# A change to a kernel

A Trainium2 kernel in raw Bass. Each change is traced through the code before it is run; then its result is given, and at the end why.

## The reference

~~~python
import numpy as np
import jax
import jax.numpy as jnp
def _softmax(x, axis=-1):
    return jax.nn.softmax(x, axis=axis)
def _gelu(x):
    return jax.nn.gelu(x, approximate=True)
def _silu(x):
    return jax.nn.silu(x)
def _sigmoid(x):
    return jax.nn.sigmoid(x)
def _layernorm(x, axis=-1, eps=1e-05):
    m = jnp.mean(x, axis=axis, keepdims=True)
    v = jnp.var(x, axis=axis, keepdims=True)
    return (x - m) / jnp.sqrt(v + eps)
def _scatter_add(tgt, idx, src, axis=0):
    return tgt.at[idx].add(src)
def _segment_sum(src, seg, n):
    return jax.ops.segment_sum(src, seg, n)
kernel_name = 'mk_adj_resnorm_d1_adj_r2_dffa20'
def setup_inputs(seed: int=0):
    np.random.seed(seed)
    _w = jnp.asarray
    def _rec_inputs():
        import jax
        import jax.numpy as jnp
        _gk = jax.random.key(seed)
        x = -0.0002928 + 1 * jax.random.normal(jax.random.fold_in(_gk, 1), (8192, 128), jnp.float32)
        _w = (1.0 + jnp.arange(8192, dtype=jnp.float32)) ** (-0.5)
        _w = _w / _w.mean()
        _pij = jnp.clip(0.000976562 * _w[:, None] * _w[None, :], 0.0, 1.0)
        _a = jax.random.uniform(jax.random.fold_in(_gk, 2), (8192, 8192)) < _pij
        _a = jnp.logical_or(_a, jnp.eye(8192, dtype=bool))
        _af = _a.astype(jnp.float32)
        _af = _af * jax.random.uniform(jax.random.fold_in(_gk, 3), (8192, 8192), jnp.float32, 0.05, 6.10351e-05)
        adj = _af
        return (x, adj)
    x, adj = _rec_inputs()
    def _L0_gnn_setup():
        import jax, jax.numpy as jnp
        import numpy as np
        N_NODES = 8192
        D_FEAT = 128
        key = jax.random.key(seed)
        k1, k2, k3, k4 = jax.random.split(key, 4)
        X = jax.random.normal(k1, (N_NODES, D_FEAT), dtype=jnp.float32)
        A_hat = jax.random.uniform(k2, (N_NODES, N_NODES), dtype=jnp.float32) / N_NODES
        w = jax.random.uniform(k3, (N_NODES,), dtype=jnp.float32)
        W_agg = jax.random.normal(k4, (D_FEAT, D_FEAT), dtype=jnp.float32) / np.sqrt(D_FEAT)
        return {'X': X, 'A_hat': A_hat, 'w': w, 'W_agg': W_agg}
    _L0_gnn_all = _L0_gnn_setup()
    _L0_gnn_in = {k: v for k, v in _L0_gnn_all.items() if k in ('w', 'W_agg')}
    del _L0_gnn_all
    return {'x': x, 'adj': adj, 'L0_gnn_w': _L0_gnn_in['w'], 'L0_gnn_W_agg': _L0_gnn_in['W_agg']}
def reference(x, adj, L0_gnn_w, L0_gnn_W_agg):
    import jax
    import jax.numpy as jnp
    def _L0_gnn_ref(X, A_hat, w, W_agg):
        import jax, jax.numpy as jnp
        import numpy as np
        N_NODES = 8192
        D_FEAT = 128
        agg = jnp.matmul(jnp.matmul(A_hat, X), W_agg)
        agg = jax.nn.relu(agg)
        s = jax.nn.sigmoid(w)[:, None]
        return s * agg + (1.0 - s) * X
    x = _layernorm(x + _L0_gnn_ref(x, adj, L0_gnn_w, L0_gnn_W_agg), axis=-1)
    return x
_drawn_inputs = setup_inputs
def setup_inputs(seed=0):
    import zlib
    import numpy as np
    out = dict(_drawn_inputs(seed))
    spreads = {}
    factors = {}
    for name, (base, spread) in spreads.items():
        noise = np.random.default_rng([zlib.crc32(name.encode()), seed]).standard_normal(out[name].shape)
        drawn = base * np.exp(spread * noise) if base else spread * noise
        out[name] = jnp.asarray(drawn.astype(out[name].dtype))
    for name, factor in factors.items():
        out[name] = (out[name] * factor).astype(out[name].dtype)
    return out
~~~

## The kernel

This version passes the check below. Lines that stand in the diff are not repeated here, as marked.

~~~python
from contextlib import ExitStack
import concourse.bass as bass
from concourse import mybir
F32 = mybir.dt.float32
F32R = mybir.dt.float32r
ALU = mybir.AluOpType
ACT = mybir.ActivationFunctionType
P = 128
# ... lines 9 to 32 stand in the diff
        def psum(name, shape):
            return ctx.enter_context(nc.psum_tensor(name, shape, F32))
        def semaphore(name):
            return ctx.enter_context(nc.semaphore(name))
# ... lines 37 to 54 stand in the diff
        square_gap = sbuf("square_gap", [P, TILES])
        deviation = sbuf("deviation", [P, TILES])
        variance = sbuf("variance", [P, TILES])
        eps = sbuf("eps", [P, 1])
        std = sbuf("std", [P, TILES])
# ... lines 60 to 72 stand in the diff
        low_ready = semaphore("low_ready")
        group_used = semaphore("group_used")
        y_copied = semaphore("y_copied")
        agg_ready = semaphore("agg_ready")
# ... lines 77 to 340 stand in the diff
    }
# ... lines 342 to 348 stand in the diff
~~~

## The check

Each version is built for the chip and then run in the instruction-level simulator with its race detector on. The run must end, and the outputs must be finite and agree with the reference within bounds. A version can fail by a data race, a semaphore race, a deadlock, NaN or inf, wrong values, a read of memory that it has not written, or a refusal by the build. The simulator fills memory that was never written with NaN and refuses most reads of bytes that still belong to an earlier tile. The race detector takes semaphore waits and drains, with what follows from them, as order. Queue order serves between TensorE's matmuls and transposes, except in the row-tile case below; on another engine it does not order a compute instruction's write after an earlier compute instruction's read, whatever the distance. It also counts as data races, when nothing orders them, two engines on one PSUM bank and 32-partition quadrant, reads included; two matmuls from different row tiles of one tiling mode into one bank and quadrant; and two Pool instructions in which different Q7 cores both read or both write the same 16 partitions, the cores being counted from each operand's start partition. A wait on an engine's compute instruction covers its earlier compute instructions. Most reads of SBUF or PSUM bytes last written under another tensor's name are refused, padding included.

## Change 1, to the kernel above

~~~diff
--- before.py
+++ after.py
@@ -9,24 +9,34 @@
 NODES = 8192
 D = 128
 EPS = 1e-5
-BLOCK = 1024
+BLOCK = 512
 BLOCKS = NODES // BLOCK
+LAST = BLOCKS - 1
 TILES = BLOCK // P
-BANK = 512
-HALVES = BLOCK // BANK
 CHUNKS = NODES // P
-GROUP_CHUNKS = 2
+GROUP_CHUNKS = 4
 GROUP = GROUP_CHUNKS * BLOCK
 GROUPS = CHUNKS // GROUP_CHUNKS
 RING = 4
 ROUNDS = GROUPS // RING
-X_PIECES = 4
-X_CHUNKS = CHUNKS // X_PIECES
-X_PIECE = X_CHUNKS * D
-X_RING = 2
-X_LOAD_AT = [0, 2, 6, 14]
-X_SPLIT_AT = [0, 4, 12, 20]
-def build(nc, adj_groups, x_chunks, x_rows, gate_w, w_agg, out_rows):
+ROUND_CHUNKS = RING * GROUP_CHUNKS
+EDGE = 2
+assert BLOCKS % 2 == 0 and GROUPS % RING == 0
+X_LOADS = [(0, 8, 0), (8, 16, 1), (16, 32, 3), (32, 48, 6), (48, 64, 9)]
+X_SPLITS = [(0, 2, 0), (2, 8, 1), (8, 16, 2), (16, 32, 3), (32, 48, 6), (48, 64, 10)]
+COPY_AT = RING
+PRODUCT_AT = RING
+GATE_AT = 2 * RING
+MIX_AT = 2 * RING + 1
+ROOT_AT = 3 * RING - 1
+INVERT_AT = 3 * RING
+NORMALIZE_AT = 3 * RING + 2
+STORE_AT = 3 * RING + 3
+def load_of(chunk_end):
+    return next(n for n, (_, end, _) in enumerate(X_LOADS) if end >= chunk_end)
+def pieces_ahead_of(group, pieces):
+    return [n for n, (_, _, ahead_of) in enumerate(pieces) if ahead_of == group]
+def build(nc, adj_groups, x_rows, gate_w, w_agg, out_rows):
     with ExitStack() as ctx:
         def sbuf(name, shape, dtype=F32):
             return ctx.enter_context(nc.sbuf_tensor(name, shape, dtype))
@@ -37,18 +47,15 @@
         adj_raw = sbuf("adj_raw", [P, RING, GROUP])
         adj_high = sbuf("adj_high", [P, RING, GROUP], F32R)
         adj_low = sbuf("adj_low", [P, RING, GROUP], F32R)
-        x_raw = sbuf("x_raw", [P, X_RING, X_PIECE])
-        x_high = sbuf("x_high", [P, CHUNKS * D], F32R)
-        x_low = sbuf("x_low", [P, CHUNKS * D], F32R)
+        x_all = sbuf("x_all", [P, CHUNKS, D])
+        x_high = sbuf("x_high", [P, CHUNKS, D], F32R)
+        x_low = sbuf("x_low", [P, CHUNKS, D], F32R)
         weights = sbuf("weights", [D, D])
         gate_logits = sbuf("gate_logits", [P, BLOCKS, TILES])
         gate = sbuf("gate", [P, BLOCKS, TILES])
         keep = sbuf("keep", [P, BLOCKS, TILES])
         y_t = sbuf("y_t", [D, TILES, P])
         rows = sbuf("rows", [P, TILES, D])
-        gated = sbuf("gated", [P, TILES, D])
-        mixed = sbuf("mixed", [P, TILES, D])
-        normed = sbuf("normed", [P, TILES, D])
         stats = sbuf("stats", [P, TILES, 6])
         mean_sum = sbuf("mean_sum", [P, TILES])
         mean_gap = sbuf("mean_gap", [P, TILES])
@@ -60,13 +67,19 @@
         var_eps = sbuf("var_eps", [P, TILES])
         guess = sbuf("guess", [P, TILES])
         square = sbuf("square", [P, TILES])
+        product = sbuf("product", [P, TILES])
         factor = sbuf("factor", [P, TILES])
         rstd = sbuf("rstd", [P, TILES])
         shift = sbuf("shift", [P, TILES])
-        y_acc = psum("y_acc", [D, 2, HALVES, BANK])
+        y_acc = psum("y_acc", [D, 2, BLOCK])
         agg = psum("agg", [P, TILES, D])
         adj_landed = [semaphore(f"adj_landed{s}") for s in range(RING)]
-        x_landed = [semaphore(f"x_landed{s}") for s in range(X_RING)]
+        first_piece_landed = semaphore("first_piece_landed")
+        last_piece_landed = semaphore("last_piece_landed")
+        x_landed = [semaphore(f"x_landed{n}") for n in range(len(X_LOADS))]
+        weights_landed = semaphore("weights_landed")
+        logits_landed = semaphore("logits_landed")
+        out_stored = semaphore("out_stored")
         x_high_ready = semaphore("x_high_ready")
         x_low_ready = semaphore("x_low_ready")
         high_ready = semaphore("high_ready")
@@ -77,264 +90,303 @@
         gated_ready = semaphore("gated_ready")
         mixed_ready = semaphore("mixed_ready")
         stats_ready = semaphore("stats_ready")
-        merge_step = semaphore("merge_step")
         variance_ready = semaphore("variance_ready")
         std_ready = semaphore("std_ready")
-        rstd_step = semaphore("rstd_step")
         rstd_ready = semaphore("rstd_ready")
         normed_ready = semaphore("normed_ready")
-        weights_landed = semaphore("weights_landed")
-        logits_landed = semaphore("logits_landed")
-        rows_landed = semaphore("rows_landed")
+        last_y_copied = semaphore("last_y_copied")
+        last_normed_ready = semaphore("last_normed_ready")
+        merge_step = semaphore("merge_step")
+        invert_step = semaphore("invert_step")
         gate_ready = semaphore("gate_ready")
         keep_ready = semaphore("keep_ready")
         eps_ready = semaphore("eps_ready")
-        out_stored = semaphore("out_stored")
         block = ctx.enter_context(nc.Block())
         @block.sync
         def _(sp):
-            def load_group(round_, slot, first_round):
-                if not first_round:
-                    sp.wait_ge(low_ready, RING * (round_ - 1) + slot + 1)
+            def free_slot(round_, slot):
+                sp.wait_ge(low_ready, ROUND_CHUNKS * (round_ - 1) + GROUP_CHUNKS * (slot + 1))
+            def load_group(round_, slot):
                 sp.dma_start(adj_raw[:, slot, :], adj_groups[round_ * RING + slot])\
                   .then_inc(adj_landed[slot], 16)
-            for r in range(ROUNDS):
+            def load_pieces(group, slot, first_landed):
+                cut = EDGE * BLOCK
+                sp.dma_start(adj_raw[:, slot, 0:cut], adj_groups[group, :, 0:cut])\
+                  .then_inc(first_landed, 16)
+                sp.dma_start(adj_raw[:, slot, cut:GROUP], adj_groups[group, :, cut:GROUP])\
+                  .then_inc(adj_landed[slot], 16)
+            for g in range(GROUPS):
+                for n in pieces_ahead_of(g, X_LOADS):
+                    c0, c1, _ = X_LOADS[n]
+                    sp.dma_start(
+                        x_all[:, c0:c1, :].rearrange("p (b t) d -> p b (t d)", t=TILES),
+                        x_rows[c0 // TILES:c1 // TILES].rearrange("b p n -> p b n"))\
+                      .then_inc(x_landed[n], 16)
+                if g == 0:
+                    load_pieces(0, 0, first_piece_landed)
+                    continue
+                if g >= RING:
+                    free_slot(g // RING, g % RING)
+                load_group(g // RING, g % RING)
+            end = BLOCKS * ROUNDS - 1
+            with sp.Fori(ROUNDS, end) as r:
                 for s in range(RING):
-                    if r * RING + s in X_LOAD_AT:
-                        piece = X_LOAD_AT.index(r * RING + s)
-                        if piece >= X_RING:
-                            sp.wait_ge(x_low_ready, piece - X_RING + 1)
-                        sp.dma_start(x_raw[:, piece % X_RING, :],
-                                     x_chunks[:, piece * X_PIECE:(piece + 1) * X_PIECE])\
-                          .then_inc(x_landed[piece % X_RING], 16)
-                    load_group(r, s, r == 0)
-            with sp.Fori(ROUNDS, BLOCKS * ROUNDS) as r:
-                for s in range(RING):
-                    load_group(r, s, False)
-        @block.gpsimd
-        def _(pool):
-            pool.dma_start(gate_logits[:, :, :], gate_w).then_inc(logits_landed, 16)
-            pool.dma_start(weights[:, :], w_agg).then_inc(weights_landed, 16)
-            pool.dma_start(rows[:, :, :], x_rows[0]).then_inc(rows_landed, 16)
-            def store(b):
-                pool.wait_ge(normed_ready, b + 1)
-                pool.dma_start(out_rows[b], normed[:, :, :]).then_inc(out_stored, 16)
-            with pool.Fori(0, BLOCKS - 1) as b:
-                pool.wait_ge(mixed_ready, b + 1)
-                pool.dma_start(rows[:, :, :], x_rows[b + 1]).then_inc(rows_landed, 16)
-                store(b)
-            store(BLOCKS - 1)
-            pool.wait_ge(out_stored, 16 * BLOCKS)
+                    free_slot(r, s)
+                    load_group(r, s)
+            for s in range(RING - 1):
+                free_slot(end, s)
+                load_group(end, s)
+            free_slot(end, RING - 1)
+            load_pieces(BLOCKS * GROUPS - 1, RING - 1, last_piece_landed)
+            sp.wait_ge(normed_ready, BLOCKS)
+            sp.wait_ge(last_normed_ready, 1)
+            sp.dma_start(out_rows[LAST], rows[:, :, :].rearrange("p t d -> p (t d)")).then_inc(out_stored, 16)
+            sp.wait_ge(out_stored, 16 * BLOCKS)
         @block.scalar
         def _(act):
-            def split_high(round_, slot, first_round):
-                act.wait_ge(adj_landed[slot], 16 * (round_ + 1))
-                if not first_round:
+            def split_high(slot, first, end):
+                part = slice(first * BLOCK, end * BLOCK)
+                nc.scalar.activation(adj_high[:, slot, part], adj_raw[:, slot, part], ACT.Copy)\
+                  .then_inc(high_ready, end - first)
+            def split_group(b, g, has_before, in_pieces=False, lands=None):
+                slot = g % RING
+                round_ = b * ROUNDS + g // RING
+                if lands is not None:
+                    act.wait_ge(lands, 16)
+                else:
+                    act.wait_ge(adj_landed[slot], 16 * (round_ + 1))
+                if has_before:
                     act.wait_ge(group_used, RING * (round_ - 1) + slot + 1)
-                nc.scalar.activation(adj_high[:, slot, :], adj_raw[:, slot, :], ACT.Copy)\
-                  .then_inc(high_ready, 1)
-            def split_x_high(piece):
-                act.wait_ge(x_landed[piece % X_RING], 16 * (piece // X_RING + 1))
-                nc.scalar.activation(x_high[:, piece * X_PIECE:(piece + 1) * X_PIECE],
-                                     x_raw[:, piece % X_RING, :], ACT.Copy)\
+                split_high(slot, 0, EDGE if in_pieces else GROUP_CHUNKS)
+                if in_pieces:
+                    if lands is not None:
+                        act.wait_ge(adj_landed[slot], 16 * (round_ + 1))
+                    split_high(slot, EDGE, GROUP_CHUNKS)
+            def split_x_high(n):
+                c0, c1, _ = X_SPLITS[n]
+                act.wait_ge(x_landed[load_of(c1)], 16)
+                nc.scalar.activation(x_high[:, c0:c1, :], x_all[:, c0:c1, :], ACT.Copy)\
                   .then_inc(x_high_ready, 1)
-            def stream(first, end):
-                with act.Fori(first, end) as r:
-                    for s in range(RING):
-                        split_high(r, s, False)
-            def copy_y(b, parity):
+            def copy_y(b, parity, tiles):
                 act.wait_ge(group_used, GROUPS * (b + 1))
-                nc.scalar.activation(y_t[:, :, :].rearrange("d t p -> d (t p)"),
-                                     y_acc[:, parity, :, :].rearrange("d h n -> d (h n)"),
-                                     ACT.Copy).then_inc(y_copied, 1)
-            def gate_agg(b, first_block):
-                act.wait_ge(agg_ready, b + 1)
+                nc.scalar.activation(y_t[:, 0:tiles, :].rearrange("d t p -> d (t p)"),
+                                     y_acc[:, parity, 0:tiles * P], ACT.Copy)\
+                  .then_inc(y_copied, 1)
+            def gate_agg(b, first_block, tile_by_tile=False):
                 if not first_block:
-                    act.wait_ge(mixed_ready, b)
+                    act.wait_ge(out_stored, 16 * b)
+                if not tile_by_tile:
+                    act.wait_ge(agg_ready, TILES * (b + 1))
                 for t in range(TILES):
-                    last = nc.scalar.activation(gated[:, t, :], agg[:, t, :], ACT.Relu,
-                                                scale=gate_of(b, t))
-                last.then_inc(gated_ready, 1)
-            def gate_of(b, t):
-                return gate[:, b, t:t + 1]
+                    if tile_by_tile:
+                        act.wait_ge(agg_ready, TILES * b + t + 1)
+                    nc.scalar.activation(rows[:, t, :], agg[:, t, :], ACT.Relu,
+                                         scale=gate[:, b, t:t + 1]).then_inc(gated_ready, 1)
             def root(b):
                 act.wait_ge(variance_ready, b + 1)
                 nc.scalar.activation(std[:, :], variance[:, :], ACT.Sqrt, bias=eps[:, 0:1])\
                   .then_inc(std_ready, 1)
-            def normalize(b, first_block):
+            def normalize(b, tiles):
                 act.wait_ge(rstd_ready, b + 1)
-                if not first_block:
-                    act.wait_ge(out_stored, 16 * b)
-                for t in range(TILES):
-                    last = nc.scalar.activation(normed[:, t, :], mixed[:, t, :], ACT.Identity,
+                for t in range(tiles):
+                    last = nc.scalar.activation(rows[:, t, :], rows[:, t, :], ACT.Identity,
                                                 scale=rstd[:, t:t + 1], bias=shift[:, t:t + 1])
                 last.then_inc(normed_ready, 1)
-            act.wait_ge(logits_landed, 16)
-            nc.scalar.activation(gate[:, :, :], gate_logits[:, :, :], ACT.Sigmoid)\
-              .then_inc(gate_ready, 1)
-            for r in range(ROUNDS):
-                for s in range(RING):
-                    if r * RING + s in X_SPLIT_AT:
-                        split_x_high(X_SPLIT_AT.index(r * RING + s))
-                    split_high(r, s, r == 0)
+            def store(b):
+                act.wait_ge(normed_ready, b + 1)
+                act.dma_start(out_rows[b], rows[:, :, :].rearrange("p t d -> p (t d)")).then_inc(out_stored, 16)
+            def stream_block(b, parity, first_block):
+                for g in range(GROUPS):
+                    if g == COPY_AT:
+                        copy_y(b - 1, 1 - parity, TILES)
+                    if g == GATE_AT:
+                        gate_agg(b - 1, first_block)
+                    if g == ROOT_AT:
+                        root(b - 1)
+                    if g == NORMALIZE_AT:
+                        normalize(b - 1, TILES)
+                    if g == STORE_AT:
+                        store(b - 1)
+                    ends = b is LAST and g >= GROUPS - RING
+                    split_group(b, g, True, in_pieces=ends,
+                                lands=last_piece_landed if ends and g == GROUPS - 1 else None)
+            act.dma_start(gate_logits[:, :, :], gate_w).then_inc(logits_landed, 16)
+            act.dma_start(weights[:, :], w_agg).then_inc(weights_landed, 16)
+            for g in range(GROUPS):
+                for n in pieces_ahead_of(g, X_SPLITS):
+                    split_x_high(n)
+                split_group(0, g, g >= RING, in_pieces=g == 0,
+                            lands=first_piece_landed if g == 0 else None)
+                if g == RING:
+                    act.wait_ge(logits_landed, 16)
+                    nc.scalar.activation(gate[:, :, :], gate_logits[:, :, :], ACT.Sigmoid)\
+                      .then_inc(gate_ready, 1)
             act.wait_ge(eps_ready, 1)
             act.wait_ge(gate_ready, 1)
-            def stream_block(b, parity, first_block):
-                r0 = b * ROUNDS
-                stream(r0, r0 + 1)
-                copy_y(b - 1, parity)
-                stream(r0 + 1, r0 + 3)
-                gate_agg(b - 1, first_block)
-                stream(r0 + 3, r0 + 5)
-                root(b - 1)
-                stream(r0 + 5, r0 + 7)
-                normalize(b - 1, first_block)
-                stream(r0 + 7, r0 + 8)
-            stream_block(1, 0, True)
-            with act.Fori(1, BLOCKS // 2) as pair:
-                stream_block(2 * pair, 1, False)
-                stream_block(2 * pair + 1, 0, False)
-            copy_y(BLOCKS - 1, 1)
-            gate_agg(BLOCKS - 1, False)
-            root(BLOCKS - 1)
-            normalize(BLOCKS - 1, False)
+            stream_block(1, 1, True)
+            with act.Fori(1, BLOCKS // 2 - 1) as pair:
+                stream_block(2 * pair, 0, False)
+                stream_block(2 * pair + 1, 1, False)
+            stream_block(LAST - 1, 0, False)
+            stream_block(LAST, 1, False)
+            copy_y(LAST, 1, TILES // 2)
+            gate_agg(LAST, False, tile_by_tile=True)
+            root(LAST)
+            normalize(LAST, TILES // 2)
         @block.vector
         def _(dve):
-            def split_low(round_, slot):
-                dve.wait_ge(high_ready, RING * round_ + slot + 1)
-                nc.vector.tensor_tensor(adj_low[:, slot, :], adj_raw[:, slot, :],
-                                        adj_high[:, slot, :].bitcast(F32), ALU.subtract)\
-                  .then_inc(low_ready, 1)
-            def split_x_low(piece):
-                dve.wait_ge(x_high_ready, piece + 1)
-                part = slice(piece * X_PIECE, (piece + 1) * X_PIECE)
-                nc.vector.tensor_tensor(x_low[:, part], x_raw[:, piece % X_RING, :],
-                                        x_high[:, part].bitcast(F32), ALU.subtract)\
+            def split_low(b, g, first, end):
+                dve.wait_ge(high_ready, CHUNKS * b + GROUP_CHUNKS * g + end)
+                slot = g % RING
+                part = slice(first * BLOCK, end * BLOCK)
+                nc.vector.tensor_tensor(adj_low[:, slot, part], adj_raw[:, slot, part],
+                                        adj_high[:, slot, part].bitcast(F32), ALU.subtract)\
+                  .then_inc(low_ready, end - first)
+            def split_group(b, g, in_pieces=False):
+                if in_pieces:
+                    split_low(b, g, 0, EDGE)
+                    split_low(b, g, EDGE, GROUP_CHUNKS)
+                else:
+                    split_low(b, g, 0, GROUP_CHUNKS)
+            def split_x_low(n):
+                c0, c1, _ = X_SPLITS[n]
+                dve.wait_ge(x_high_ready, n + 1)
+                nc.vector.tensor_tensor(x_low[:, c0:c1, :], x_all[:, c0:c1, :],
+                                        x_high[:, c0:c1, :].bitcast(F32), ALU.subtract)\
                   .then_inc(x_low_ready, 1)
-            def stream(first, end):
-                with dve.Fori(first, end) as r:
-                    for s in range(RING):
-                        split_low(r, s)
-            def mix(b, first_block):
-                dve.wait_ge(gated_ready, b + 1)
-                dve.wait_ge(rows_landed, 16 * (b + 1))
-                if not first_block:
-                    dve.wait_ge(normed_ready, b)
+            def mix(b, tile_by_tile=False):
+                if not tile_by_tile:
+                    dve.wait_ge(gated_ready, TILES * (b + 1))
                 for t in range(TILES):
-                    last = nc.vector.scalar_tensor_tensor(mixed[:, t, :], rows[:, t, :],
-                                                          keep[:, b, t:t + 1], gated[:, t, :],
-                                                          ALU.mult, ALU.add)
+                    if tile_by_tile:
+                        dve.wait_ge(gated_ready, TILES * b + t + 1)
+                    last = nc.vector.scalar_tensor_tensor(
+                        rows[:, t, :], x_all[:, b * TILES + t, :], keep[:, b, t:t + 1],
+                        rows[:, t, :], ALU.mult, ALU.add)
                 last.then_inc(mixed_ready, 1)
                 dve.wait_ge(mixed_ready, b + 1)
                 for t in range(TILES):
-                    last = nc.vector.bn_stats(stats[:, t, :], mixed[:, t, :])
+                    last = nc.vector.bn_stats(stats[:, t, :], rows[:, t, :])
                 last.then_inc(stats_ready, 1)
                 dve.wait_ge(stats_ready, b + 1)
                 even_mean, even_dev = stats[:, :, 1], stats[:, :, 2]
                 odd_mean, odd_dev = stats[:, :, 4], stats[:, :, 5]
+                MERGE_STEPS = 2
+                nc.vector.tensor_tensor(mean_gap[:, :], even_mean, odd_mean, ALU.subtract)
                 nc.vector.tensor_tensor(mean_sum[:, :], even_mean, odd_mean, ALU.add)
-                nc.vector.tensor_tensor(mean_gap[:, :], even_mean, odd_mean, ALU.subtract)
                 nc.vector.tensor_tensor(deviation[:, :], even_dev, odd_dev, ALU.add)\
                   .then_inc(merge_step, 1)
-                dve.wait_ge(merge_step, 2 * b + 1)
+                dve.wait_ge(merge_step, MERGE_STEPS * b + 1)
                 nc.vector.scalar_tensor_tensor(square_gap[:, :], mean_gap[:, :], 0.25,
                                                mean_gap[:, :], ALU.mult, ALU.mult)\
                   .then_inc(merge_step, 1)
-                dve.wait_ge(merge_step, 2 * b + 2)
+                dve.wait_ge(merge_step, MERGE_STEPS * b + 2)
                 nc.vector.scalar_tensor_tensor(variance[:, :], deviation[:, :], 1.0 / D,
                                                square_gap[:, :], ALU.mult, ALU.add)\
                   .then_inc(variance_ready, 1)
             def invert(b):
-                def step(instruction, n):
-                    instruction.then_inc(rstd_step, 1)
-                    dve.wait_ge(rstd_step, RSTD_STEPS * b + n)
-                RSTD_STEPS = 5
+                INVERT_STEPS = 5
                 dve.wait_ge(std_ready, b + 1)
                 nc.vector.tensor_scalar(var_eps[:, :], variance[:, :], EPS, None, ALU.add)
-                step(nc.vector.reciprocal(guess[:, :], std[:, :]), 1)
-                step(nc.vector.tensor_tensor(square[:, :], guess[:, :], guess[:, :], ALU.mult), 2)
-                step(nc.vector.tensor_tensor(factor[:, :], square[:, :], var_eps[:, :],
-                                             ALU.mult), 3)
-                step(nc.vector.tensor_scalar(factor[:, :], factor[:, :], -0.5, 1.5,
-                                             ALU.mult, ALU.add), 4)
-                step(nc.vector.tensor_tensor(rstd[:, :], guess[:, :], factor[:, :], ALU.mult), 5)
+                nc.vector.reciprocal(guess[:, :], std[:, :]).then_inc(invert_step, 1)
+                dve.wait_ge(invert_step, INVERT_STEPS * b + 1)
+                nc.vector.tensor_tensor(square[:, :], guess[:, :], guess[:, :], ALU.mult)\
+                  .then_inc(invert_step, 1)
+                dve.wait_ge(invert_step, INVERT_STEPS * b + 2)
+                nc.vector.tensor_tensor(product[:, :], square[:, :], var_eps[:, :], ALU.mult)\
+                  .then_inc(invert_step, 1)
+                dve.wait_ge(invert_step, INVERT_STEPS * b + 3)
+                nc.vector.tensor_scalar(factor[:, :], product[:, :], -0.5, 1.5,
+                                        ALU.mult, ALU.add).then_inc(invert_step, 1)
+                dve.wait_ge(invert_step, INVERT_STEPS * b + 4)
+                nc.vector.tensor_tensor(rstd[:, :], guess[:, :], factor[:, :], ALU.mult)\
+                  .then_inc(invert_step, 1)
+                dve.wait_ge(invert_step, INVERT_STEPS * b + 5)
                 nc.vector.scalar_tensor_tensor(shift[:, :], mean_sum[:, :], -0.5, rstd[:, :],
                                                ALU.mult, ALU.mult).then_inc(rstd_ready, 1)
+            def stream_block(b):
+                for g in range(GROUPS):
+                    if g == MIX_AT:
+                        mix(b - 1)
+                    if g == INVERT_AT:
+                        invert(b - 1)
+                    split_group(b, g, in_pieces=b is LAST and g >= GROUPS - RING)
             nc.vector.memset(eps[:, :], EPS).then_inc(eps_ready, 1)
+            for g in range(GROUPS):
+                for n in pieces_ahead_of(g, X_SPLITS):
+                    split_x_low(n)
+                split_group(0, g, in_pieces=g == 0)
             dve.wait_ge(gate_ready, 1)
-            nc.vector.tensor_scalar(keep[:, :, :], gate[:, :, :], -1.0, 2.0, ALU.mult, ALU.add)\
-              .then_inc(keep_ready, 1)
-            for r in range(ROUNDS):
-                for s in range(RING):
-                    if r * RING + s in X_SPLIT_AT:
-                        split_x_low(X_SPLIT_AT.index(r * RING + s))
-                    split_low(r, s)
+            nc.vector.tensor_scalar(keep[:, :, :], gate[:, :, :], -1.0, 2.0,
+                                    ALU.mult, ALU.add).then_inc(keep_ready, 1)
             dve.wait_ge(keep_ready, 1)
-            def stream_block(b, first_block):
-                r0 = b * ROUNDS
-                stream(r0, r0 + 4)
-                mix(b - 1, first_block)
-                stream(r0 + 4, r0 + 6)
-                invert(b - 1)
-                stream(r0 + 6, r0 + 8)
-            stream_block(1, True)
-            with dve.Fori(2, BLOCKS) as b:
-                stream_block(b, False)
-            mix(BLOCKS - 1, False)
-            invert(BLOCKS - 1)
+            with dve.Fori(1, LAST) as b:
+                stream_block(b)
+            stream_block(LAST)
+            half = TILES // 2
+            dve.wait_ge(group_used, GROUPS * BLOCKS)
+            nc.vector.tensor_copy(y_t[:, half:TILES, :].rearrange("d t p -> d (t p)"),
+                                  y_acc[:, LAST % 2, half * P:BLOCK]).then_inc(last_y_copied, 1)
+            mix(LAST, tile_by_tile=True)
+            invert(LAST)
+            dve.wait_ge(rstd_ready, BLOCKS)
+            for t in range(half, TILES):
+                last = nc.vector.tensor_scalar(rows[:, t, :], rows[:, t, :], rstd[:, t:t + 1],
+                                               shift[:, t:t + 1], ALU.mult, ALU.add)
+            last.then_inc(last_normed_ready, 1)
         @block.tensor
         def _(pe):
-            def second_product(b, first_block):
-                pe.wait_ge(y_copied, b + 1)
-                if not first_block:
-                    pe.wait_ge(gated_ready, b)
-                for t in range(TILES):
-                    last = nc.tensor.matmul(agg[:, t, :], y_t[:, t, :], weights[:, :],
-                                            start=True, stop=True)
-                last.then_inc(agg_ready, 1)
-            def stream_block(b, parity, position):
-                for g in range(GROUPS):
-                    slot = g % RING
-                    if b is FIRST and g % (GROUPS // X_PIECES) == 0:
-                        pe.wait_ge(x_high_ready, g // (GROUPS // X_PIECES) + 1)
-                        pe.wait_ge(x_low_ready, g // (GROUPS // X_PIECES) + 1)
-                    pe.wait_ge(low_ready, GROUPS * b + g + 1)
-                    if g == 0 and position >= 2:
+            def second_product(first, end):
+                for t in range(first, end):
+                    nc.tensor.matmul(agg[:, t, :], y_t[:, t, :], weights[:, :],
+                                     start=True, stop=True).then_inc(agg_ready, 1)
+            def stream_block(b, parity, before):
+                for chunk in range(CHUNKS):
+                    g, c = divmod(chunk, GROUP_CHUNKS)
+                    if before == 0:
+                        for n, (first, _, _) in enumerate(X_SPLITS):
+                            if first == chunk:
+                                pe.wait_ge(x_low_ready, n + 1)
+                    if c % EDGE == 0:
+                        pe.wait_ge(low_ready, CHUNKS * b + chunk + EDGE)
+                    if chunk == 0 and before >= 2:
                         pe.wait_ge(y_copied, b - 1)
-                    for c in range(GROUP_CHUNKS):
-                        chunk = g * GROUP_CHUNKS + c
-                        for x_part, adj_part in ((x_high, adj_high), (x_low, adj_high)):
-                            for h in range(HALVES):
-                                at = c * BLOCK + h * BANK
-                                last = nc.tensor.matmul(
-                                    y_acc[:, parity, h, :],
-                                    x_part[:, chunk * D:(chunk + 1) * D],
-                                    adj_part[:, slot, at:at + BANK],
-                                    start=(chunk == 0 and x_part is x_high
-                                           and adj_part is adj_high),
-                                    stop=(chunk == CHUNKS - 1 and x_part is x_low))
-                    last.then_inc(group_used, 1)
-                    if g == 2 * RING - 1 and position >= 1:
-                        second_product(b - 1, position == 1)
-            FIRST = 0
+                    if c == 0 and g == PRODUCT_AT and before >= 1:
+                        pe.wait_ge(y_copied, b)
+                        if before >= 2:
+                            pe.wait_ge(gated_ready, TILES * (b - 1))
+                        second_product(0, TILES)
+                    part = slice(c * BLOCK, (c + 1) * BLOCK)
+                    for n, (x_part, adj_part) in enumerate(
+                            ((x_high, adj_high), (x_high, adj_low), (x_low, adj_high))):
+                        last = nc.tensor.matmul(y_acc[:, parity, :], x_part[:, chunk, :],
+                                                adj_part[:, g % RING, part],
+                                                start=(chunk == 0 and n == 0),
+                                                stop=(chunk == CHUNKS - 1 and n == 2))
+                    if c == GROUP_CHUNKS - 1:
+                        last.then_inc(group_used, 1)
+            stream_block(0, 0, 0)
             pe.wait_ge(weights_landed, 16)
-            stream_block(FIRST, 0, 0)
             stream_block(1, 1, 1)
             with pe.Fori(1, BLOCKS // 2) as pair:
                 stream_block(2 * pair, 0, 2)
                 stream_block(2 * pair + 1, 1, 2)
-            second_product(BLOCKS - 1, False)
+            pe.wait_ge(gated_ready, TILES * LAST)
+            pe.wait_ge(y_copied, BLOCKS)
+            second_product(0, TILES // 2)
+            pe.wait_ge(last_y_copied, 1)
+            second_product(TILES // 2, TILES)
 def kernel(x, adj, L0_gnn_w, L0_gnn_W_agg):
     import concourse.bacc as bacc
     import numpy as np
     from concourse.bass_utils import run_bass_kernel_spmd
+    assert TILES == GROUP_CHUNKS
     adj_groups = np.ascontiguousarray(
-        np.asarray(adj).reshape(BLOCKS, P, TILES, P, GROUPS, GROUP_CHUNKS)
-        .transpose(0, 4, 3, 5, 2, 1)).reshape(BLOCKS * GROUPS, P, GROUP)
+        np.asarray(adj).reshape(BLOCKS, P, TILES, GROUPS, P, GROUP_CHUNKS)
+        .transpose(0, 3, 4, 5, 2, 1)).reshape(BLOCKS * GROUPS, P, GROUP)
     arrays = {
         "adj_groups": adj_groups,
-        "x_chunks": np.ascontiguousarray(x).reshape(P, CHUNKS * D),
-        "x_rows": np.ascontiguousarray(x).reshape(BLOCKS, P, TILES, D),
+        "x_rows": np.ascontiguousarray(x).reshape(BLOCKS, P, TILES * D),
         "gate_w": np.ascontiguousarray(
             np.asarray(L0_gnn_w).reshape(BLOCKS, P, TILES).transpose(1, 0, 2)),
         "w_agg": np.ascontiguousarray(L0_gnn_W_agg),
@@ -342,7 +394,7 @@
     nc = bacc.Bacc("TRN2", target_bir_lowering=False, num_devices=1)
     ins = [nc.dram_tensor(name, a.shape, mybir.dt.from_np(a.dtype), kind="ExternalInput").ap()
            for name, a in arrays.items()]
-    out = nc.dram_tensor("out_rows", (BLOCKS, P, TILES, D), F32, kind="ExternalOutput").ap()
+    out = nc.dram_tensor("out_rows", (BLOCKS, P, TILES * D), F32, kind="ExternalOutput").ap()
     build(nc, *ins, out)
     result = run_bass_kernel_spmd(nc, [arrays], core_ids=[0])
     return result.results[0]["out_rows"].reshape(NODES, D)
~~~

### Trace

1. Hunks in order.
 - Constants: BLOCK 512, BLOCKS 16, LAST 15, TILES 4, GROUP_CHUNKS 4, GROUP 2048, GROUPS 16, RING 4, ROUNDS 4; X_LOADS, X_SPLITS and the *_AT positions are new.
 - Buffers: x_raw becomes resident x_all; gated, mixed and normed fold into rows; product added; y_acc is [D, 2, 512].
 - Semaphores: per-load x_landed, first_piece_landed, last_piece_landed, last_y_copied, last_normed_ready, invert_step.
 - sync: x loads, piece loads, last store. gpsimd block removed. scalar: splits, copy_y by tile count, gate into rows, stores.
 - vector: splits in pieces, mix in rows, tail copy of y_t and half of the normalize.
 - tensor: three products per chunk, second_product by ranges with one increment per tile.
 - Host: adj and x layouts.

2. Space. The three adj buffers take 4·2048·4 = 32 KiB each, and x_all, x_high and x_low 32 KiB each: 192 KiB. y_t and rows add 2 KiB each, the rest under 3 KiB. About 199 KiB is below 208. y_acc takes two 2 KiB banks, one per parity; agg [P, 4, 128] takes one bank.

3. Layouts. The adj reshape makes column g·512 + pk·4 + c into chunk 4g + c, partition pk. x_rows gives x_all[p, 4b + t] = row 512b + 4p + t. With TILES equal to GROUP_CHUNKS (asserted), the contraction rows match. Free index c·512 + t·128 + p agrees with y_t[d, t, p], the gate layout and out_rows.

4. Do the loads count right? Group 0 sends its first half to first_piece_landed and the rest to adj_landed[0], so 16 is round 0's value there. Slot 3 in round 63 likewise gives adj_landed[3] = 16·64, which `16 * (round_ + 1)` asks for. free_slot(1, 0) wants low_ready 4, the value after group 0; free_slot(63, 3) wants 16·62 + 16 = 1008, the value after group 251. The low split waited on the high split, so both readers of adj_raw are done.

5. x pieces: split (2, 8) waits x_landed[0], (8, 16) waits x_landed[1], (48, 64) waits x_landed[4]. PE waits x_low_ready n + 1 at chunks 0, 2, 8, 16, 32, 48. Every chunk is written before it is read.

6. Are adj_high and adj_low overwritten early? ACT waits `RING * (round_ - 1) + slot + 1` on group_used, the group four back; DVE waits on high_ready and so inherits that. PE's `CHUNKS * b + chunk + EDGE` is 2 at chunk 0 and 1024 at the last even chunk, equal to the total. Increments of 2 and 4 on compute semaphores are new; the Trainium skill's overview speaks of compute increments by 1, without a printed refusal of larger ones, so this stays a small build risk.

7. Deadlock in block b? ACT copies y before its group 4, and the 16b groups needed were split already. PE's product at group 4 waits y_copied b. ACT's gate at 8 needs that product, which needs only splits through group 3. DVE mix before 9 needs the gate. ACT root before 11 needs the mix, and DVE invert before 12 needs the root. ACT normalize before 14 needs the invert. No cycle. Loop trips: ACT runs 1, 2–13, 14, 15; DVE 1–14, 15; PE 0, 1, 2–15. Parities agree: block 15 uses bank 1.

8. Is rows safe as one buffer? gate_agg(b) waits out_stored 16·b. The mix waits gated_ready, bn_stats waits mixed_ready, and normalize waits rstd_ready, which covers the bn_stats reads. The store waits normed_ready. The final SP store follows the earlier ACT stores through the wait of 240 in gate_agg(15), so out_stored has an ordered sequence up to 256.

9. DVE scratch: mean_sum is rewritten in mix(b+1) after gated_ready, which follows ACT's normalize(b) and its rstd_ready wait. variance is read for var_eps before the reciprocal whose invert_step is awaited. The remaining steps have their own waits.

10. PSUM in the steady state. copy_y(b−1) reads one parity while PE writes the other; PE's `y_copied, b - 1` frees the older bank. agg is rewritten after gated_ready 4(b−1), and ACT reads it after agg_ready 4(b+1), when all four tiles are done. No two engines meet in a bank here.

11. The tail is different. ACT runs `copy_y(LAST, 1, TILES // 2)`: after group_used ≥ 256 it reads y_acc[:, 1, 0:256]. DVE does `dve.wait_ge(group_used, GROUPS * BLOCKS)`, also 256, and then reads `y_acc[:, LAST % 2, half * P:BLOCK]`, that is y_acc[:, 1, 256:512]. The columns are disjoint, but parity 1 is one 2 KiB bank, and both reads cover all 128 partitions.

12. Does anything order those two reads? ACT's copy increments y_copied, which only PE waits on. DVE's copy increments last_y_copied, which again only PE waits on. ACT does not wait for DVE beforehand, nor DVE for ACT. Both become ready at the same increment from PE. The Trainium skill's PSUM page says that VectorE and ScalarE reads of one bank and quadrant collide even at disjoint columns, reads included, with wrong data read. The check counts that pair as a data race.

13. The tail's agg has a second case. PE issues `second_product(0, TILES // 2)` with an increment per tile. ACT with tile_by_tile waits `TILES * b + t + 1` = 61 and then reads agg[:, 0, :], while the matmul into agg[:, 1, :], same bank and quadrants, has nothing ordering it against that read. Tiles 2 and 3 repeat it: PE waits only last_y_copied. This too is unordered access to one bank by two engines.

14. The other tail accesses: y_t halves are disjoint SBUF columns, and PE waits on both copies. DVE normalizes tiles 2 and 3 of rows after rstd_ready 16, ACT tiles 0 and 1, and SP waits for both. These close.

15. Weighing: layouts, counts and order in the body hold, and the build should accept the version apart from the small risk in step 6. The faults of steps 11–13 are structural, with no wait between the pairs on any schedule. The first met is expected to be the ACT and DVE reads of y_acc bank 1 in the last block, followed by PE and ACT on agg. The forecast is a data race reported as a PSUM bank conflict.

Verdict before the run: it fails with a data race (chance of passing: 4 in 100).

### Result

The version failed with a data race.

~~~text
PsumBankConflict: PSUM bank conflict (core 0): Activation READ(y_acc) and the earlier DVE READ(y_acc) both use PSUM bank 1, partitions 0-31, and nothing orders them: the earlier instruction is DVE instruction #570 and engine Activation is only synchronized with DVE instructions through #569.
Prior Instruction I-1040 : DVE TensorCopy wait:S[group_used]>=256 out=[dt.float32@y_t_set+256:[[512, 128], [1, 256]]] in=[dt.float32@y_acc_set+768:[[1024, 128], [1, 256]]]  update:S[last_y_copied]++1
Current Instruction I-727 : ACT Activation wait:S[group_used]>=256 out=[dt.float32@y_t_set:[[512, 128], [1, 256]]] in=[dt.float32@y_acc_set+512:[[1024, 128], [1, 256]], 0, 1, 0] func=ActivationFunctionType.Copy  update:S[y_copied]++1
~~~

## Trying a fix

Steps 11 and 12 found this fault: the message's Activation READ(y_acc), columns 0 to 255, and DVE TensorCopy #570, columns 256 to 511, share bank 1 behind group_used>=256. Step 13's PE and ACT pair on agg is the same slip, so it is mended too.

~~~diff
--- before.py
+++ after.py
@@ -230,6 +230,7 @@
             stream_block(LAST - 1, 0, False)
             stream_block(LAST, 1, False)
+            act.wait_ge(last_y_copied, 1)
             copy_y(LAST, 1, TILES // 2)
-            gate_agg(LAST, False, tile_by_tile=True)
+            gate_agg(LAST, False)
             root(LAST)
             normalize(LAST, TILES // 2)
~~~

The wait on last_y_copied puts ACT's read of bank 1 after DVE's. The plain gate_agg waits for agg_ready 64, so all four products precede its reads of agg. DVE's copy needs only group_used 256, whose splits ACT has already issued, and PE needs both copies, so no cycle appears. DVE's mix still takes gated_ready 61 to 64 one by one. What remains is a hidden second fault or a build refusal, neither found in the counts. Chance of passing: 88 in 100.

The patched version passed the check.

The patched version passed, though it was not run on a chip. The patch cures both pairs: each now has a wait between its engines. It gives up the simultaneous halves of the `y_acc` copy and the overlap of PE's tail products with ACT's gating; DVE's mix still goes tile by tile. A PSUM bank for each tile of `agg` would keep that second overlap. No run tested the `gate_agg` hunk alone.

## Why change 1 failed

The rule that decides the case comes from the check and the Trainium skill's PSUM page: two engines on one bank and quadrant conflict unless something orders them, reads and disjoint columns included. Before the change, Activation alone copied `y_acc`, and it read `agg` only after the increment on the last product's matmul.

A chip can be harmed: the page records ScalarE and VectorE reads of one bank and quadrant that overlap in time raising `PSUM_COLLISION`, and the colliding readers mostly getting wrong data, with fewer wrong elements for smaller footprints. The failing version was not run on a chip.

The trace in hindsight. Steps 11 and 12 decided it, and they hold. One sentence of step 7 is false, without harm to its conclusion: PE's `low_ready` wait at chunk 16 stands before `second_product(0, TILES)`, so the product needs the splits through group 4, not only through group 3. ACT and DVE make those before the gate at 8, so there is still no cycle.

Step 13's second fault stands in the code of the failing version, where no wait keeps PE's next product off the bank that ACT reads. No message showed it, because the first conflict ended the run. The patched version does not have it: `gate_agg(LAST, False)` waits for `agg_ready` 64 before its first read.

Step 6 left open whether compute increments above 1 are accepted. The failing run reached its tail, and the patched version keeps such increments and passed, so build and simulator take them; neither version was run on a chip.

To carry over. When a change splits the evacuation of a PSUM tensor between Activation and DVE, or starts reading tiles while PE still writes others, map each access to its 2 KiB bank and quadrant. For every two accesses by different engines to the same bank and quadrant, find an order made by waits or drains, directly or through what follows from them; disjoint columns do not separate them.
